# A change to a kernel

A Trainium2 kernel in raw Bass. Each change is traced through the code before it is run; then its result is given, and at the end why.

## The inputs

From the reference program:

~~~python
kernel_name = 'mk_adj_preln_d1_adj_r2_d8f14c'
_drawn_inputs = setup_inputs
def setup_inputs(seed: int=0):
    np.random.seed(seed)
    _w = jnp.asarray
    def _rec_inputs():
        import jax
        import jax.numpy as jnp
        _gk = jax.random.key(seed)
        x = -0.0005207 + 1.001 * jax.random.normal(jax.random.fold_in(_gk, 1), (4096, 128), jnp.float32)
        _a = jax.random.bernoulli(jax.random.fold_in(_gk, 2), 0.000488281, (4096, 4096))
        _a = jnp.logical_or(_a, jnp.swapaxes(_a, -1, -2))
        _a = jnp.logical_or(_a, jnp.eye(4096, dtype=bool))
        adj = _a.astype(jnp.int32)
        return (x, adj)
    x, adj = _rec_inputs()
    def _L0_gnn_setup():
        import jax, jax.numpy as jnp
        import numpy as np
        N = 4096
        D_IN = 128
        D_OUT = 128
        NEG_INF = -9000000000000000.0
        key = jax.random.key(seed)
        k1, k2, k3, k4 = jax.random.split(key, 4)
        node_features = jax.random.normal(k1, (N, D_IN), dtype=jnp.float32)
        adjacency_matrix = jax.random.randint(k2, (N, N), 0, 2, dtype=jnp.int32)
        W = jax.random.normal(k3, (D_OUT, D_IN), dtype=jnp.float32) / np.sqrt(D_IN)
        b_W = jnp.zeros((D_OUT,), dtype=jnp.float32)
        a_vec = jax.random.normal(k4, (2 * D_OUT,), dtype=jnp.float32) / np.sqrt(2 * D_OUT)
        b_a = jnp.zeros((1,), dtype=jnp.float32)
        return {'node_features': node_features, 'adjacency_matrix': adjacency_matrix, 'W': W, 'b_W': b_W, 'a_vec': a_vec, 'b_a': b_a}
    _L0_gnn_all = _L0_gnn_setup()
    _L0_gnn_in = {k: v for k, v in _L0_gnn_all.items() if k in ('W', 'b_W', 'a_vec', 'b_a')}
    del _L0_gnn_all
    return {'x': x, 'adj': adj, 'L0_gnn_W': _L0_gnn_in['W'], 'L0_gnn_b_W': _L0_gnn_in['b_W'], 'L0_gnn_a_vec': _L0_gnn_in['a_vec'], 'L0_gnn_b_a': _L0_gnn_in['b_a']}
def setup_inputs(seed=0):
    import zlib
    import numpy as np
    out = dict(_drawn_inputs(seed))
    spreads = {'L0_gnn_b_W': (0.0, 0.1)}
    factors = {}
    for name, (base, spread) in spreads.items():
        noise = np.random.default_rng([zlib.crc32(name.encode()), seed]).standard_normal(out[name].shape)
        drawn = base * np.exp(spread * noise) if base else spread * noise
        out[name] = jnp.asarray(drawn.astype(out[name].dtype))
    for name, factor in factors.items():
        out[name] = (out[name] * factor).astype(out[name].dtype)
    return out
~~~

## The kernel

This version passes the check below. Parts that the changes do not touch are left out, as marked.

~~~python
from contextlib import ExitStack
import concourse.bass as bass
from concourse import mybir
P = 128
ALU = mybir.AluOpType
ACT = mybir.ActivationFunctionType
F32 = mybir.dt.float32
I32 = mybir.dt.int32
BF16 = mybir.dt.bfloat16
F16 = mybir.dt.float16
AX_X = mybir.AxisListType.X
AX_XY = mybir.AxisListType.XY
RMAX = bass.bass_isa.ReduceOp.max
LN_EPS = 1e-5
SLOPE = 0.2
NEG_INF = -9e15
FEATURE_TOP = 256.0
WEIGHT_TOP = 128.0
LOW_SCALE = 2048.0
SPREAD_MAX = 15.0
def gat_layer_kernel(nc, x, adj, W, b_W, a_vec, b_a, out):
    N, DIN = x.shape
    DOUT = W.shape[0]
    assert DIN == P and DOUT == P and N % P == 0
    NT = N // P
    NF = DOUT + 1
    BT = 8
    BC = BT * P
    NB = N // BC
    QC = N // 2
    PER = 2
    NIT = NT // PER
    LEAD = 2
    AHEAD = 3
    CT = 4
    NCH = NT // CT
    STEPS = 8
    with ExitStack() as ctx:
        def sb(name, shape, dt):
            return ctx.enter_context(nc.sbuf_tensor(name, shape, dt))
        def sem(name):
            return ctx.enter_context(nc.semaphore(name))
        adj_sb = sb("adj_sb", [P, 2 * PER, QC], I32)
        sgn = sb("sgn", [P, PER, N], BF16)
        code = sb("code", [P, PER, N], BF16)
        t_row = sb("t_row", [P, N], F32)
        ct = sb("ct", [P, 4, BC], F16)
        dt_ = sb("dt_", [P, 4, BC], F16)
        U = sb("U", [P, NT, 2 * NF], F16)
        V = sb("V", [P, NT, 2 * NF], F16)
        H = sb("H", [P, NT, NF], F32)
        x_sb = sb("x_sb", [P, NT, DIN], F32)
        Z = sb("Z", [P, NT, NF], F32)
        hT = sb("hT", [P, CT * P * 2], F32)
        fin = sb("fin", [P, PER, 2, 2 * NF], F32)
        mix = sb("mix", [P, PER, 3, DOUT], F32)
        Wn = sb("Wn", [P, DIN], F32)
        WT = sb("WT", [P, DOUT + 2], F32)
        a_sb = sb("a_sb", [P, 2], F32)
        b_col = sb("b_col", [P, 1], F32)
        b_row = sb("b_row", [P, DOUT], F32)
        ba_row = sb("ba_row", [P, 1], F32)
        ident = sb("ident", [P, P], F32)
        identb = sb("identb", [P, P], BF16)
        ones = sb("ones", [P, P], F32)
        wa2 = sb("wa2", [P, P], F32)
        bbc = sb("bbc", [P, P], F32)
        stats = sb("stats", [P, NT, 6], F32)
        mv = sb("mv", [P, NT, 2], F32)
        rstd = sb("rstd", [P, 2, NT], F32)
        cc = sb("cc", [P, 2], F32)
        scol = sb("scol", [P, NT], F32)
        negs = sb("negs", [P, NT], F32)
        tcol = sb("tcol", [P, NT], F32)
        zz = sb("zz", [P, 4, NT], F32)
        ab = sb("ab", [P, 2, NT], F32)
        ew = sb("ew", [P, 4, NT], F32)
        tmx = sb("tmx", [P, 2, NCH], F32)
        tt = sb("tt", [P, 8], F32)
        gg = sb("gg", [P, 8], F32)
        den = sb("den", [P, NT], F32)
        rg = sb("rg", [P, NT], F32)
        low_unit = sb("low_unit", [P, DOUT], F32)
        rden = sb("rden", [P, NT], F32)
        bad = sb("bad", [P, NT + 4], F32)
        flag = sb("flag", [P, 1], I32)
# ... lines 87 to 94 stand in the diff
            return ps_t[:, i, :].bitcast(BF16)
        s_adj = [sem(f"s_adj{i}") for i in range(2 * PER)]
        s_x = [sem(f"s_x{i}") for i in range(NCH // 2)]
        s_w = sem("s_w")
        s_cst = sem("s_cst")
        s_bbc = sem("s_bbc")
        s_wsq = sem("s_wsq")
        s_wT = sem("s_wT")
        s_wTs = sem("s_wTs")
        s_wa = sem("s_wa")
        s_was = sem("s_was")
        s_dve = sem("s_dve")
        s_act = sem("s_act")
        s_pl = sem("s_pl")
        s_g = sem("s_g")
        s_var = sem("s_var")
        s_std = sem("s_std")
        s_xn = sem("s_xn")
        s_xT = sem("s_xT")
        s_hT = sem("s_hT")
        s_h = sem("s_h")
        s_hs = sem("s_hs")
        s_tr = sem("s_tr")
# ... lines 118 to 127 stand in the diff
        d_ready = sem("d_ready")
        c_ready = sem("c_ready")
        mm_done = sem("mm_done")
        fin_a = sem("fin_a")
# ... lines 132 to 151 left out
        adj_t = adj.rearrange("(g p) n -> p g n", p=P)
        x_t = x.rearrange("(g p) d -> p g d", p=P)
        out_t = out.rearrange("(g p) d -> p g d", p=P)
        def chained(eng, s):
            count = [0]
            def step(ins):
                count[0] += 1
                ins.then_inc(s, 1)
# ... lines 160 to 350 stand in the diff
                with eng.Fori(first, NIT - 1) as it:
                    body(it)
                body(NIT - 1)
            def past(eng, s, it, per, value):
                if isinstance(it, int):
                    if per * it + value > 0:
                        eng.wait_ge(s, per * it + value)
                else:
# ... lines 359 to 364 stand in the diff
                for k in range(PER):
                    for stage in stages:
                        back, at = divmod(finish_step(k, stage), PER * NB)
                        if at == n and not (isinstance(it, int) and it < back):
                            finish(it - back, k, stage)
            def finishes_after(stages, finish):
                for k in range(PER):
                    for stage in stages:
                        if finish_step(k, stage) >= PER * NB:
# ... lines 374 to 379 stand in the diff
                        past(sp, sgn_ready, it, 2 * PER, h + 1 - 2 * PER)
                        sp.dma_start(adj_sb[:, h:h + 1, :],
                                     adj_t[:, bass.ds(tile[h // 2], 1), (h % 2) * QC:(h % 2 + 1) * QC]
                                     ).then_inc(s_adj[h], 16)
                def store(it):
                    first = it * PER if isinstance(it, int) else sp.snap(it * PER)
                    past(sp, res_ready, it, PER, PER)
                    sp.dma_start(out_t[:, bass.ds(first, PER), :],
                                 Z[:, bass.ds(first, PER), 0:DOUT]).then_inc(s_out, 16)
                load(1)
                with sp.Fori(2, NIT) as it:
                    load(it)
                    store(it - 2)
                store(NIT - 2)
                store(NIT - 1)
# ... lines 395 to 400 stand in the diff
                    nc.scalar.activation(sgn[:, h // 2, (h % 2) * QC:(h % 2 + 1) * QC], adj_sb[:, h, :], ACT.Sign,
                                         bias=c_half[:, 0:1]).then_inc(sgn_ready, 1)
                def c_part(it, n):
                    past(act, d_ready, it, PER * NB, n + 1)
                    past(act, mm_done, it, PER * NB, n + 1 - 4)
                    nc.scalar.activation(ct[:, n % 4, :], tbank(n % 4), ACT.Relu,
                                         bias=c_one[:, 0:1]).then_inc(c_ready, 1)
                def finish(it, k, stage):
                    past(act, mm_done, it, PER * NB, NB * (k + 1))
# ... lines 410 to 431 stand in the diff
                    r = slice((n % NB) * BC, (n % NB + 1) * BC)
                    nc.vector.scalar_tensor_tensor(code[:, n // NB, r], t_row[:, r],
                                                   negs[:, bass.ds(it * PER + n // NB, 1)],
                                                   sgn[:, n // NB, r], ALU.is_gt, ALU.add).then_inc(code_ready, 1)
                def d_part(it, n):
                    past(dve, tp_ready, it, PER * NB, n + 1)
                    past(dve, mm_done, it, PER * NB, n + 1 - 4)
                    nc.vector.tensor_scalar(dt_[:, n % 4, :], tbank(n % 4), 1.0, None,
                                            ALU.is_equal).then_inc(d_ready, 1)
                def finish(it, k, stage):
                    g = bass.ds(it * PER + k, 1)
                    if stage == 1:
                        past(dve, fin_a, it, PER, k + 1)
                        nc.vector.scalar_tensor_tensor(fin[:, k, 1, :], ps_a[:, 2 * k + 1, 0:2 * NF],
                                                       ab[:, 1, g], fin[:, k, 0, :],
                                                       ALU.mult, ALU.add).then_inc(fin_b, 1)
                    elif stage == 2:
                        past(dve, fin_b, it, PER, k + 1)
                        nc.vector.scalar_tensor_tensor(den[:, g], fin[:, k, 1, 2 * NF - 1:2 * NF], 1.0 / LOW_SCALE,
                                                       fin[:, k, 1, DOUT:NF], ALU.mult, ALU.add).then_inc(s_den, 1)
                    elif stage == 3:
                        past(dve, s_den, it, PER, k + 1)
                        nc.vector.reciprocal(rden[:, g], den[:, g]).then_inc(s_rden, 1)
                    else:
# ... lines 456 to 472 stand in the diff
                dve.wait_ge(s_bad, 1)
                nc.vector.tensor_reduce(bad[:, NT + 1:NT + 2], bad[:, 0:NT + 1], AX_X, ALU.max).then_inc(s_bad, 1)
                dve.wait_ge(s_bad, 3)
# ... lines 476 to 481 stand in the diff
                        pool.wait_ge(fin_b, it * PER + k + 1)
                        nc.gpsimd.tensor_tensor(mix[:, k, 0, :], fin[:, k, 1, NF:2 * NF - 1], low_unit[:],
                                                ALU.mult).then_inc(p_low, 1)
                        pool.wait_ge(p_low, it * PER + k + 1)
                        nc.gpsimd.tensor_tensor(mix[:, k, 1, :], mix[:, k, 0, :],
                                                fin[:, k, 1, 0:DOUT], ALU.add).then_inc(p_sum, 1)
                        pool.wait_ge(p_sum, it * PER + k + 1)
                        pool.wait_ge(s_rg, it * PER + k + 1)
                        nc.gpsimd.tensor_tensor(mix[:, k, 2, :], mix[:, k, 1, :],
                                                rg[:, g].to_broadcast([P, DOUT]), ALU.mult).then_inc(p_att, 1)
                        pool.wait_ge(p_att, it * PER + k + 1)
                        nc.gpsimd.tensor_tensor(Z[:, g, 0:DOUT], mix[:, k, 2:3, :], x_sb[:, g, :],
                                                ALU.add).then_inc(res_ready, 1)
                pool.wait_ge(s_bad, 2)
                nc.gpsimd.partition_all_reduce(bad[:, NT + 2:NT + 3], bad[:, NT + 1:NT + 2], P,
                                               RMAX).then_inc(s_bad, 1)
            @block.tensor
            def _(pe):
                def transposes(it, n):
                    past(pe, code_ready, it, PER * NB, n + 1)
                    past(pe, c_ready, it, PER * NB, n + 1 - 4)
                    for j in range(BT):
                        col = (n % NB) * BC + j * P
                        ins = nc.tensor.transpose(tbank(n % 4)[:, j * P:(j + 1) * P],
                                                  code[:, n // NB, col:col + P], identb[:])
                    ins.then_inc(tp_ready, 1)
# ... lines 508 to 513 stand in the diff
                        jt = (n % NB) * BT + j
                        for m, (part, data) in enumerate(((ct, U), (dt_, V))):
# ... lines 516 to 531 stand in the diff
                      sgn[:, :, :].rearrange("p a n -> p (a n)").bitcast(F32)]
            conn, score, keep = halves
            pT = hT
            acc = ps_a[:, 0, 0:NF]
# ... lines 536 to 538 left out
            def _(pool):
                with pool.If(needed(pool) > 0):
                    with pool.Fori(0, NT) as g:
                        pool.dma_start(conn, adj_t[:, bass.ds(g, 1), :]).then_inc(g_adj, 16)
                        pool.wait_ge(g_res, g + 1)
                        pool.dma_start(out_t[:, bass.ds(g, 1), :], Z[:, bass.ds(g, 1), 0:DOUT]).then_inc(g_out, 16)
                        pool.wait_ge(g_out, g * 16 + 16)
            @block.vector
            def _(dve):
                with dve.If(needed(dve) > 0):
                    with dve.Fori(0, NT) as g:
                        g1 = bass.ds(g, 1)
                        done = [0]
                        def step(ins):
                            done[0] += 1
                            ins.then_inc(g_dve, 1)
                            dve.wait_ge(g_dve, g * STEPS + done[0])
# ... lines 556 to 563 left out
                        nc.vector.tensor_scalar(tt[:, 6:7], tt[:, 5:6], -1.0, None, ALU.mult).then_inc(g_sc, 1)
                        dve.wait_ge(g_mm, g * (NT // 4) + NT // 4)
                        step(nc.vector.reciprocal(rden[:, g1], den[:, g1]))
                        nc.vector.scalar_tensor_tensor(Z[:, g1, 0:DOUT], ps_a[:, 0:1, 0:DOUT], rden[:, g1],
                                                       x_sb[:, g1, :], ALU.mult, ALU.add).then_inc(g_res, 1)
                        assert done[0] == STEPS
            @block.scalar
            def _(act):
                with act.If(needed(act) > 0):
                    with act.Fori(0, NT) as g:
                        act.wait_ge(g_sc, g + 1)
                        nc.scalar.activation(keep, score, ACT.Exp, bias=tt[:, 6:7],
                                             accum_out=den[:, bass.ds(g, 1)]).then_inc(g_exp, 1)
                        for q in range(NT // 4):
                            act.wait_ge(g_tp, g * (NT // 4) + q + 1)
                            nc.scalar.activation(pT[:, 0:512], ps_t[:, 0, :], ACT.Copy).then_inc(g_ev, 1)
                            act.wait_ge(g_mm, g * (NT // 4) + q + 1)
# ... lines 581 to 612 left out
~~~

## The check

Each version is built for the chip and then run in the instruction-level simulator with its race detector on. The run must end, and the outputs must be finite and agree with the reference within bounds. A version can fail by a data race, a semaphore race, a deadlock, NaN or inf, wrong values, a read of memory that it has not written, or a refusal by the build. The simulator fills memory that was never written with NaN and refuses most reads of bytes that still belong to an earlier tile.

## Change 1, to the kernel above

~~~diff
--- before.py
+++ after.py
@@ -87,8 +87,12 @@
         c_half = sb("c_half", [P, 1], F32)
         c_one = sb("c_one", [P, 1], F32)
         c_eps = sb("c_eps", [P, 1], F32)
+        uf = sb("uf", [P, 2, CT, NF], F32)
+        wsq = uf[:, 0, 0, 0:DIN]
         vf = sb("vf", [P, 2, CT, NF], F32)
         vd = sb("vd", [P, 2, CT, NF], F32)
+        tx = sb("tx", [P, 2], F32)
+        warm = sb("warm", [P, 1], F32)
         ps_t = ctx.enter_context(nc.psum_tensor("ps_t", [P, 4, 512], F32))
         ps_a = ctx.enter_context(nc.psum_tensor("ps_a", [P, 4, 512], F32))
         def tbank(i):
@@ -118,10 +122,20 @@
         s_z = sem("s_z")
         s_T = sem("s_T")
         s_ew = sem("s_ew")
-        s_vf = [sem("s_uf"), sem("s_vf")]
-        s_hi = [sem("s_uhi"), sem("s_vhi")]
-        s_df = [sem("s_udf"), sem("s_vdf")]
-        s_lo = [sem("s_ulo"), sem("s_vlo")]
+        u_low = sem("u_low")
+        v_scaled = sem("v_scaled")
+        v_high = sem("v_high")
+        v_left = sem("v_left")
+        v_low = sem("v_low")
+        s_rs = sem("s_rs")
+        s_st = sem("s_st")
+        s_hd = sem("s_hd")
+        s_tp = sem("s_tp")
+        s_neg = sem("s_neg")
+        s_ex = sem("s_ex")
+        s_ab = sem("s_ab")
+        s_idb = sem("s_idb")
+        s_xb = sem("s_xb")
         sgn_ready = sem("sgn_ready")
         code_ready = sem("code_ready")
         tp_ready = sem("tp_ready")
@@ -160,191 +174,6 @@
                 eng.wait_ge(s, count[0])
             return step
         with nc.Block() as block:
-            @block.sync
-            def _(sp):
-                for c in range(0, NCH, 2):
-                    sp.dma_start(x_sb[:, c * CT:(c + 2) * CT, :],
-                                 x_t[:, c * CT:(c + 2) * CT, :]).then_inc(s_x[c // 2], 16)
-                for h in range(2 * PER):
-                    sp.dma_start(adj_sb[:, h, :],
-                                 adj_t[:, h // 2, (h % 2) * QC:(h % 2 + 1) * QC]).then_inc(s_adj[h], 16)
-            @block.gpsimd
-            def _(pool):
-                step = chained(pool, s_pl)
-                nc.gpsimd.memset(ones[:], 1.0)
-                step(nc.gpsimd.memset(ident[:], 0.0))
-                step(nc.gpsimd.affine_select(out=ident[:], in_=ident[:], compare_op=ALU.not_equal, fill=1.0,
-                                             base=0, pattern=[[-1, P]], channel_multiplier=1))
-                nc.gpsimd.memset(c_half[:], -0.5)
-                nc.gpsimd.memset(c_one[:], -1.0)
-                nc.gpsimd.memset(low_unit[:], 1.0 / LOW_SCALE)
-                nc.gpsimd.memset(c_eps[:], LN_EPS)
-                nc.gpsimd.tensor_copy(identb[:], ident[:]).then_inc(s_cst, 1)
-                pool.wait_ge(s_g, 1)
-                nc.gpsimd.partition_all_reduce(gg[:, 3:4], gg[:, 2:3], P, RMAX).then_inc(s_g, 1)
-                pool.wait_ge(s_ew, 2)
-                for c in range(NCH):
-                    r = slice(c * CT, (c + 1) * CT)
-                    if c >= 1:
-                        pool.wait_ge(s_lo[1], c)
-                    nc.gpsimd.tensor_tensor(vf[:, 1], H[:, r, :],
-                                            ew[:, 3, r].to_broadcast([P, CT, NF]), ALU.mult).then_inc(s_vf[1], 1)
-                    pool.wait_ge(s_hi[1], c + 1)
-                    nc.gpsimd.tensor_tensor(vd[:, 1], vf[:, 1], V[:, r, 0:NF], ALU.subtract).then_inc(s_df[1], 1)
-            @block.scalar
-            def _(act):
-                act.dma_start(Wn[:], W).then_inc(s_w, 16)
-                for k in range(2):
-                    act.dma_start(a_sb[:, k:k + 1], a_vec[k * P:(k + 1) * P].rearrange("(p a) -> p a", a=1)
-                                  ).then_inc(s_w, 16)
-                act.dma_start(b_col[:], b_W.rearrange("(p a) -> p a", a=1)).then_inc(s_w, 16)
-                act.dma_start(b_row[:], b_W.rearrange("(a n) -> a n", a=1).to_broadcast([P, 128])).then_inc(s_w, 16)
-                act.dma_start(ba_row[:], b_a.rearrange("(a n) -> a n", a=1).to_broadcast([P, 1])).then_inc(s_w, 16)
-                act.wait_ge(s_cst, 1)
-                act.wait_ge(s_wsq, 1)
-                nc.scalar.activation(gg[:, 1:2], gg[:, 0:1], ACT.Sqrt).then_inc(s_wsq, 1)
-                act.wait_ge(s_var, 1)
-                nc.scalar.activation(rstd[:, 0, :], mv[:, :, 1], ACT.Sqrt, bias=c_eps[:, 0:1]).then_inc(s_std, 1)
-                for c in range(NCH):
-                    act.wait_ge(s_xT, c + 1)
-                    if c >= 2:
-                        act.wait_ge(s_h, c - 1)
-                    nc.scalar.activation(hT[:, (c % 2) * 512:(c % 2) * 512 + 512], ps_t[:, c % 2, :],
-                                         ACT.Relu).then_inc(s_hT, 1)
-                    act.wait_ge(s_h, c + 1)
-                    act.wait_ge(s_was, 3)
-                    nc.scalar.activation(t_row[:, c * 512:(c + 1) * 512], ps_t[:, 2 + c % 2, :],
-                                         ACT.Identity, bias=cc[:, 1:2]).then_inc(s_tr, 1)
-                act.wait_ge(s_z, 1)
-                nc.scalar.activation(ew[:, 0, :], tcol[:], ACT.Exp, bias=tt[:, 2:3])
-                nc.scalar.activation(ew[:, 1, :], tcol[:], ACT.Exp, bias=tt[:, 3:4], scale=SLOPE)
-                nc.scalar.activation(ab[:, 0, :], zz[:, 1, :], ACT.Exp)
-                nc.scalar.activation(ab[:, 1, :], zz[:, 2, :], ACT.Exp).then_inc(s_z, 1)
-                for c in range(NCH):
-                    r = slice(c * CT, (c + 1) * CT)
-                    for k, dst in ((0, U), (1, V)):
-                        act.wait_ge(s_vf[k], c + 1)
-                        nc.scalar.activation(dst[:, r, 0:NF], vf[:, k], ACT.Copy).then_inc(s_hi[k], 1)
-                    for k, dst in ((0, U), (1, V)):
-                        act.wait_ge(s_df[k], c + 1)
-                        nc.scalar.activation(dst[:, r, NF:2 * NF], vd[:, k], ACT.Copy,
-                                             scale=LOW_SCALE).then_inc(s_lo[k], 1)
-            @block.vector
-            def _(dve):
-                step = chained(dve, s_dve)
-                dve.wait_ge(s_w, 96)
-                step(nc.vector.tensor_tensor(bbc[:], Wn[:], Wn[:], ALU.mult))
-                nc.vector.tensor_reduce(gg[:, 0:1], bbc[:], AX_X, ALU.add).then_inc(s_wsq, 1)
-                dve.wait_ge(s_wsq, 2)
-                step(nc.vector.scalar_tensor_tensor(gg[:, 4:5], b_col[:], -1.0, b_col[:], ALU.mult, ALU.max))
-                step(nc.vector.tensor_scalar(gg[:, 5:6], gg[:, 1:2], 1.01 * float(DIN) ** 0.5, 1e-30,
-                                             ALU.mult, ALU.max))
-                nc.vector.tensor_tensor(gg[:, 2:3], gg[:, 5:6], gg[:, 4:5], ALU.add).then_inc(s_g, 1)
-                dve.wait_ge(s_g, 2)
-                step(nc.vector.reciprocal(gg[:, 6:7], gg[:, 3:4]))
-                dve.wait_ge(s_cst, 1)
-                nc.vector.tensor_scalar(H[:, :, DOUT], ones[:, 0:NT], gg[:, 3:4], None, ALU.mult)
-                nc.vector.tensor_scalar(bbc[:], ones[:], b_col[:, 0:1], None, ALU.mult).then_inc(s_bbc, 1)
-                dve.wait_ge(s_wT, 1)
-                nc.vector.tensor_copy(WT[:, 0:DOUT], ps_a[:, 0, 0:DOUT]).then_inc(s_wTs, 1)
-                dve.wait_ge(s_wa, 1)
-                nc.vector.tensor_copy(WT[:, DOUT:DOUT + 2], ps_a[:, 1, 0:2]).then_inc(s_was, 1)
-                nc.vector.tensor_scalar(wa2[:], ones[:], ps_a[:, 1, 1:2], None, ALU.mult).then_inc(s_was, 1)
-                step(nc.vector.tensor_copy(cc[:], ps_a[:, 2, 0:2]))
-                nc.vector.tensor_tensor(cc[:, 0:1], cc[:, 0:1], ba_row[:], ALU.add).then_inc(s_was, 1)
-                for g in range(NT):
-                    if g % (2 * CT) == 0:
-                        dve.wait_ge(s_x[g // (2 * CT)], 16)
-                    last = nc.vector.bn_stats(stats[:, g, :], x_sb[:, g, :])
-                step(last)
-                for g in range(NT):
-                    last = nc.vector.bn_aggr(mv[:, g, :], stats[:, g, :])
-                last.then_inc(s_var, 1)
-                dve.wait_ge(s_std, 1)
-                step(nc.vector.reciprocal(rstd[:, 1, :], rstd[:, 0, :]))
-                def normalise(c):
-                    for g in range(c * CT, (c + 1) * CT):
-                        last = nc.vector.tensor_scalar(Z[:, g, 0:DIN], x_sb[:, g, :], mv[:, g, 0:1],
-                                                       rstd[:, 1, g:g + 1], ALU.subtract, ALU.mult)
-                    last.then_inc(s_xn, 1)
-                normalise(0)
-                normalise(1)
-                for c in range(NCH):
-                    if c + 2 < NCH:
-                        normalise(c + 2)
-                    k = 2 * (c % 2)
-                    dve.wait_ge(s_h, c + 1)
-                    for j in range(2):
-                        nc.vector.tensor_tensor(
-                            H[:, c * CT + 2 * j:c * CT + 2 * j + 2, 0:DOUT],
-                            ps_a[:, k + j, 0:260].rearrange("p (a n) -> p a n", a=2)[:, :, 0:DOUT],
-                            b_row[:].rearrange("p (a n) -> p a n", a=1).to_broadcast([P, 2, DOUT]), ALU.add)
-                    for j in range(2):
-                        r = slice(c * CT + 2 * j, c * CT + 2 * j + 2)
-                        v = ps_a[:, k + j, 0:260].rearrange("p (a n) -> p a n", a=2)
-                        nc.vector.tensor_scalar(scol[:, r], v[:, :, DOUT], cc[:, 0:1], None, ALU.add)
-                        last = nc.vector.tensor_scalar(tcol[:, r], v[:, :, DOUT + 1], cc[:, 1:2], None, ALU.add)
-                    last.then_inc(s_hs, 1)
-                    dve.wait_ge(s_tr, c + 1)
-                    nc.vector.tensor_reduce(tmx[:, 0, c:c + 1], t_row[:, c * 512:(c + 1) * 512], AX_X, ALU.max)
-                    last = nc.vector.tensor_reduce(tmx[:, 1, c:c + 1], t_row[:, c * 512:(c + 1) * 512], AX_X, ALU.min)
-                step(last)
-                nc.vector.tensor_reduce(tt[:, 0:1], tmx[:, 0, :], AX_X, ALU.max)
-                step(nc.vector.tensor_reduce(tt[:, 1:2], tmx[:, 1, :], AX_X, ALU.min))
-                nc.vector.tensor_scalar(tt[:, 2:3], tt[:, 0:1], -1.0, None, ALU.mult)
-                nc.vector.tensor_scalar(tt[:, 3:4], tt[:, 0:1], -SLOPE, None, ALU.mult)
-                nc.vector.tensor_tensor(tt[:, 4:5], tt[:, 0:1], tt[:, 1:2], ALU.subtract)
-                nc.vector.tensor_scalar(negs[:], scol[:], -1.0, None, ALU.mult)
-                step(nc.vector.tensor_scalar(zz[:, 0, :], scol[:], tt[:, 0:1], 1.0 - SLOPE, ALU.add, ALU.mult))
-                nc.vector.tensor_scalar(zz[:, 1, :], zz[:, 0, :], 0.0, None, ALU.min)
-                nc.vector.tensor_scalar(bad[:, NT:NT + 1], tt[:, 4:5], SPREAD_MAX, -1.0, ALU.is_le, ALU.mult)
-                nc.vector.tensor_scalar(zz[:, 2, :], zz[:, 0, :], -1.0, 0.0, ALU.mult, ALU.min).then_inc(s_z, 1)
-                dve.wait_ge(s_z, 2)
-                for k in range(2):
-                    nc.vector.tensor_scalar(ew[:, 2 + k, :], ew[:, k, :], gg[:, 6:7], FEATURE_TOP * WEIGHT_TOP,
-                                            ALU.mult, ALU.mult).then_inc(s_ew, 1)
-                dve.wait_ge(s_ew, 2)
-                for c in range(NCH):
-                    r = slice(c * CT, (c + 1) * CT)
-                    if c >= 1:
-                        dve.wait_ge(s_lo[0], c)
-                    nc.vector.tensor_tensor(vf[:, 0], H[:, r, :],
-                                            ew[:, 2, r].to_broadcast([P, CT, NF]), ALU.mult).then_inc(s_vf[0], 1)
-                    dve.wait_ge(s_hi[0], c + 1)
-                    nc.vector.tensor_tensor(vd[:, 0], vf[:, 0], U[:, r, 0:NF], ALU.subtract).then_inc(s_df[0], 1)
-            @block.tensor
-            def _(pe):
-                pe.wait_ge(s_cst, 1)
-                pe.wait_ge(s_w, 96)
-                nc.tensor.transpose(ps_a[:, 0, 0:P], Wn[:], ident[:]).then_inc(s_wT, 1)
-                pe.wait_ge(s_bbc, 1)
-                nc.tensor.matmul(ps_a[:, 1, 0:2], Wn[:], a_sb[:], start=True, stop=True)
-                nc.tensor.matmul(ps_a[:, 2, 0:2], bbc[:], a_sb[:], start=True, stop=True).then_inc(s_wa, 1)
-                pe.wait_ge(s_was, 3)
-                pe.wait_ge(s_wTs, 1)
-                def transposes(c):
-                    pe.wait_ge(s_xn, c + 1)
-                    if c >= 2:
-                        pe.wait_ge(s_hT, c - 1)
-                    for j in range(CT):
-                        last = nc.tensor.transpose(ps_t[:, c % 2, j * P:(j + 1) * P],
-                                                   Z[:, c * CT + j, 0:DIN], ident[:])
-                    last.then_inc(s_xT, 1)
-                transposes(0)
-                for c in range(NCH):
-                    if c + 1 < NCH:
-                        transposes(c + 1)
-                    pe.wait_ge(s_hT, c + 1)
-                    if c >= 2:
-                        pe.wait_ge(s_hs, c - 1)
-                        pe.wait_ge(s_tr, c - 1)
-                    h = hT[:, (c % 2) * 512:(c % 2) * 512 + 512]
-                    for j in range(CT):
-                        nc.tensor.matmul(ps_a[:, 2 * (c % 2) + j // 2, (j % 2) * 130:(j % 2) * 130 + 130],
-                                         h[:, j * P:(j + 1) * P], WT[:], start=(j % 2 == 0), stop=(j % 2 == 1),
-                                         skip_group_check=True)
-                    nc.tensor.matmul(ps_t[:, 2 + c % 2, :], wa2[:], h, start=True, stop=True).then_inc(s_h, 1)
-        with nc.Block() as block:
             def rounds(eng, body, first=1):
                 for it in range(first):
                     body(it)
@@ -359,6 +188,13 @@
                     eng.wait_ge(s, it * per + value)
             def last_round(it):
                 return isinstance(it, int) and it == NIT - 1
+            def hooked(step, before):
+                def body(it):
+                    for n in range(PER * NB):
+                        if isinstance(it, int) and it == 0 and n in before:
+                            before[n]()
+                        step(it, n)
+                return body
             def finish_step(k, stage):
                 return NB * (k + 1) + LEAD + stage
             def finishes(it, n, stages, finish):
@@ -374,6 +210,13 @@
                             finish(NIT - 1, k, stage)
             @block.sync
             def _(sp):
+                for c in range(NCH // 2):
+                    sp.dma_start(x_sb[:, 2 * c * CT:2 * (c + 1) * CT, :],
+                                 x_t[:, 2 * c * CT:2 * (c + 1) * CT, :]).then_inc(s_x[c], 16)
+                sp.wait_ge(s_w, 96)
+                for h in range(2 * PER):
+                    sp.dma_start(adj_sb[:, h, :],
+                                 adj_t[:, h // 2, (h % 2) * QC:(h % 2 + 1) * QC]).then_inc(s_adj[h], 16)
                 def load(it):
                     tile = [sp.snap(it * PER + k) if not isinstance(it, int) else it * PER + k for k in range(PER)]
                     for h in range(2 * PER):
@@ -395,6 +238,13 @@
                 sp.wait_ge(s_out, 16 * NIT)
             @block.scalar
             def _(act):
+                act.dma_start(Wn[:], W).then_inc(s_w, 16)
+                for k in range(2):
+                    act.dma_start(a_sb[:, k:k + 1], a_vec[k * P:(k + 1) * P].rearrange("(p a) -> p a", a=1)
+                                  ).then_inc(s_w, 16)
+                act.dma_start(b_col[:], b_W.rearrange("(p a) -> p a", a=1)).then_inc(s_w, 16)
+                act.dma_start(b_row[:], b_W.rearrange("(a n) -> a n", a=1).to_broadcast([P, DOUT])).then_inc(s_w, 16)
+                act.dma_start(ba_row[:], b_a.rearrange("(a n) -> a n", a=1).to_broadcast([P, 1])).then_inc(s_w, 16)
                 def signs(it, h):
                     past(act, s_adj[h], it, 16, 16)
                     past(act, code_ready, it, PER * NB, 2 * h + 2 - PER * NB)
@@ -410,22 +260,82 @@
                     past(act, res_ready, it, PER, k + 1 - PER)
                     nc.scalar.activation(fin[:, k, 0, :], ps_a[:, 2 * k, 0:2 * NF], ACT.Copy,
                                          scale=ab[:, 0, bass.ds(it * PER + k, 1)]).then_inc(fin_a, 1)
-                def body(it):
-                    for n in range(PER * NB):
-                        if n % 2 == 0:
-                            h = n // 2 + AHEAD
-                            if h < 2 * PER:
-                                signs(it, h)
-                            elif not last_round(it):
-                                signs(it + 1, h - 2 * PER)
-                        c_part(it, n)
-                        finishes(it, n, [0], finish)
-                for h in range(AHEAD):
-                    signs(0, h)
-                rounds(act, body, first=2)
+                def std(q):
+                    r = slice(2 * CT * q, 2 * CT * (q + 1))
+                    act.wait_ge(s_var, q + 1)
+                    nc.scalar.activation(rstd[:, 0, r], mv[:, r, 1], ACT.Sqrt, bias=c_eps[:, 0:1]).then_inc(s_std, 1)
+                def relu_chunk(c):
+                    act.wait_ge(s_xT, c + 1)
+                    if c >= 2:
+                        act.wait_ge(s_h, c - 1)
+                    nc.scalar.activation(hT[:, (c % 2) * 512:(c % 2) * 512 + 512], ps_t[:, c % 2, :],
+                                         ACT.Relu).then_inc(s_hT, 1)
+                def take_chunk(c):
+                    act.wait_ge(s_h, c + 1)
+                    if c == 0:
+                        act.wait_ge(s_was, 3)
+                    nc.scalar.activation(t_row[:, c * 512:(c + 1) * 512], ps_t[:, 2 + c % 2, :],
+                                         ACT.Identity, bias=cc[:, 1:2]).then_inc(s_tr, 1)
+                    act.wait_ge(s_st, c + 1)
+                    k = 2 * (c % 2)
+                    nc.scalar.activation(
+                        H[:, c * CT:(c + 1) * CT, 0:DOUT].rearrange("p (k a) n -> p k a n", k=2),
+                        ps_a[:, k:k + 2, 0:2 * (DOUT + 2)].rearrange("p k (a n) -> p k a n", a=2)[:, :, :, 0:DOUT],
+                        ACT.Copy).then_inc(s_hs, 1)
+                def high(c):
+                    act.wait_ge(v_scaled, c + 1)
+                    nc.scalar.activation(V[:, c * CT:(c + 1) * CT, 0:NF], vf[:, c % 2], ACT.Copy).then_inc(v_high, 1)
+                def low(c):
+                    act.wait_ge(v_left, c + 1)
+                    nc.scalar.activation(V[:, c * CT:(c + 1) * CT, NF:2 * NF], vd[:, c % 2], ACT.Copy,
+                                         scale=LOW_SCALE).then_inc(v_low, 1)
+                act.wait_ge(s_cst, 1)
+                act.wait_ge(s_wsq, 1)
+                nc.scalar.activation(gg[:, 1:2], gg[:, 0:1], ACT.Sqrt).then_inc(s_wsq, 1)
+                std(0)
+                relu_chunk(0)
+                std(1)
+                for c in range(NCH):
+                    if c + 1 < NCH:
+                        relu_chunk(c + 1)
+                    take_chunk(c)
+                    if c < 2:
+                        std(c + 2)
+                    if c == 2:
+                        nc.scalar.activation(warm[:], c_half[:], ACT.Exp)
+                    if c in (3, 5):
+                        signs(0, c // 2 - 1)
+                signs(0, 2)
+                def weights():
+                    act.wait_ge(s_T, 1)
+                    nc.scalar.activation(ew[:, 0, :], tcol[:], ACT.Exp, bias=tt[:, 2:3]).then_inc(s_ex, 1)
+                    nc.scalar.activation(ew[:, 1, :], tcol[:], ACT.Exp, bias=tt[:, 3:4], scale=SLOPE).then_inc(s_ex, 1)
+                    act.wait_ge(s_z, 1)
+                    nc.scalar.activation(ab[:, 0, :], zz[:, 1, :], ACT.Exp)
+                    nc.scalar.activation(ab[:, 1, :], zz[:, 2, :], ACT.Exp).then_inc(s_ab, 1)
+                def split_v(*pieces):
+                    for kind, c in pieces:
+                        kind(c)
+                before = {
+                    2: lambda: (weights(), split_v((high, 0), (high, 1), (low, 0))),
+                    3: lambda: split_v((high, 2), (low, 1), (high, 3), (low, 2), (high, 4), (low, 3)),
+                    4: lambda: split_v((high, 5), (low, 4), (high, 6), (low, 5)),
+                    5: lambda: split_v((high, 7), (low, 6), (low, 7)),
+                }
+                def step(it, n):
+                    if n % 2 == 0:
+                        h = n // 2 + AHEAD
+                        if h < 2 * PER:
+                            signs(it, h)
+                        elif not last_round(it):
+                            signs(it + 1, h - 2 * PER)
+                    c_part(it, n)
+                    finishes(it, n, [0], finish)
+                rounds(act, hooked(step, before), first=2)
                 finishes_after([0], finish)
             @block.vector
             def _(dve):
+                step_ = chained(dve, s_dve)
                 def codes(it, n):
                     past(dve, sgn_ready, it, 2 * PER, n // 2 + 1)
                     past(dve, tp_ready, it, PER * NB, n + 1 - PER * NB)
@@ -456,17 +366,95 @@
                         past(dve, s_rden, it, PER, k + 1)
                         nc.vector.tensor_scalar(rg[:, g], rden[:, g], gg[:, 3:4], None,
                                                 ALU.mult).then_inc(s_rg, 1)
-                def body(it):
-                    for n in range(PER * NB):
-                        if n + LEAD < PER * NB:
-                            codes(it, n + LEAD)
-                        elif not last_round(it):
-                            codes(it + 1, n + LEAD - PER * NB)
-                        d_part(it, n)
-                        finishes(it, n, [1, 2, 3, 4], finish)
+                def statistics(q):
+                    dve.wait_ge(s_x[q], 16)
+                    for g in range(2 * CT * q, 2 * CT * (q + 1)):
+                        last = nc.vector.bn_stats(stats[:, g, :], x_sb[:, g, :])
+                    step_(last)
+                    for g in range(2 * CT * q, 2 * CT * (q + 1)):
+                        last = nc.vector.bn_aggr(mv[:, g, :], stats[:, g, :])
+                    last.then_inc(s_var, 1)
+                def inverse(q):
+                    r = slice(2 * CT * q, 2 * CT * (q + 1))
+                    dve.wait_ge(s_std, q + 1)
+                    nc.vector.reciprocal(rstd[:, 1, r], rstd[:, 0, r]).then_inc(s_rs, 1)
+                def s_and_t(c):
+                    k = 2 * (c % 2)
+                    r = slice(c * CT, (c + 1) * CT)
+                    v = ps_a[:, k:k + 2, 0:2 * (DOUT + 2)].rearrange("p k (a n) -> p k a n", a=2)
+                    dve.wait_ge(s_h, c + 1)
+                    nc.vector.tensor_scalar(scol[:, r].rearrange("p (k a) -> p k a", k=2), v[:, :, :, DOUT],
+                                            cc[:, 0:1], None, ALU.add)
+                    nc.vector.tensor_scalar(tcol[:, r].rearrange("p (k a) -> p k a", k=2), v[:, :, :, DOUT + 1],
+                                            cc[:, 1:2], None, ALU.add).then_inc(s_st, 1)
+                def split_u(c):
+                    r = slice(c * CT, (c + 1) * CT)
+                    step_(nc.vector.tensor_tensor(uf[:, 0], H[:, r, :],
+                                                  ew[:, 2, r].to_broadcast([P, CT, NF]), ALU.mult))
+                    step_(nc.vector.tensor_copy(U[:, r, 0:NF], uf[:, 0]))
+                    if c >= 1:
+                        dve.wait_ge(u_low, c)
+                    step_(nc.vector.tensor_tensor(uf[:, 1], uf[:, 0], U[:, r, 0:NF], ALU.subtract))
+                    nc.vector.tensor_scalar(U[:, r, NF:2 * NF], uf[:, 1], LOW_SCALE, None, ALU.mult).then_inc(u_low, 1)
+                dve.wait_ge(s_w, 96)
+                step_(nc.vector.tensor_tensor(wsq, Wn[:], Wn[:], ALU.mult))
+                nc.vector.tensor_reduce(gg[:, 0:1], wsq, AX_X, ALU.add).then_inc(s_wsq, 1)
+                dve.wait_ge(s_cst, 1)
+                nc.vector.tensor_scalar(bbc[:], ones[:], b_col[:, 0:1], None, ALU.mult).then_inc(s_bbc, 1)
+                statistics(0)
+                inverse(0)
+                dve.wait_ge(s_wsq, 2)
+                nc.vector.tensor_scalar(gg[:, 2:3], gg[:, 1:2], 1.01 * float(DIN) ** 0.5, 1e-30,
+                                        ALU.mult, ALU.max).then_inc(s_g, 1)
+                dve.wait_ge(s_wT, 1)
+                nc.vector.tensor_copy(WT[:, 0:DOUT], ps_a[:, 0, 0:DOUT]).then_inc(s_wTs, 1)
+                dve.wait_ge(s_wa, 1)
+                nc.vector.tensor_copy(WT[:, DOUT:DOUT + 2], ps_a[:, 1, 0:2]).then_inc(s_was, 1)
+                nc.vector.tensor_scalar(wa2[:], ones[:], ps_a[:, 1, 1:2], None, ALU.mult).then_inc(s_was, 1)
+                step_(nc.vector.tensor_copy(cc[:], ps_a[:, 2, 0:2]))
+                nc.vector.tensor_tensor(cc[:, 0:1], cc[:, 0:1], ba_row[:], ALU.add).then_inc(s_was, 1)
+                dve.wait_ge(s_was, 3)
+                for q in range(1, NCH // 2):
+                    statistics(q)
+                    inverse(q)
+                    s_and_t(q - 1)
+                dve.wait_ge(s_g, 2)
+                step_(nc.vector.reciprocal(gg[:, 6:7], gg[:, 3:4]))
+                nc.vector.tensor_scalar(H[:, :, DOUT], ones[:, 0:NT], gg[:, 3:4], None, ALU.mult).then_inc(s_hd, 1)
+                for c in range(NCH // 2 - 1, NCH):
+                    s_and_t(c)
+                dve.wait_ge(s_st, NCH)
+                nc.vector.tensor_reduce(tt[:, 0:1], tcol[:], AX_X, ALU.max)
+                nc.vector.tensor_reduce(tt[:, 1:2], tcol[:], AX_X, ALU.min, negate=True).then_inc(s_tp, 1)
+                nc.vector.tensor_scalar(negs[:], scol[:], -1.0, None, ALU.mult).then_inc(s_neg, 1)
+                dve.wait_ge(s_tp, 2)
+                nc.vector.tensor_scalar(tt[:, 2:3], tx[:, 0:1], -1.0, None, ALU.mult)
+                nc.vector.tensor_scalar(tt[:, 3:4], tx[:, 0:1], -SLOPE, None, ALU.mult).then_inc(s_T, 1)
+                nc.vector.tensor_tensor(tt[:, 4:5], tx[:, 0:1], tx[:, 1:2], ALU.add)
+                step_(nc.vector.tensor_scalar(zz[:, 0, :], scol[:], tx[:, 0:1], 1.0 - SLOPE, ALU.add, ALU.mult))
+                nc.vector.tensor_scalar(zz[:, 1, :], zz[:, 0, :], 0.0, None, ALU.min)
+                nc.vector.tensor_scalar(bad[:, NT:NT + 1], tt[:, 4:5], SPREAD_MAX, -1.0, ALU.is_le, ALU.mult)
+                nc.vector.tensor_scalar(zz[:, 2, :], zz[:, 0, :], -1.0, 0.0, ALU.mult, ALU.min).then_inc(s_z, 1)
+                for k in range(2):
+                    dve.wait_ge(s_ex, k + 1)
+                    nc.vector.tensor_scalar(ew[:, 2 + k, :], ew[:, k, :], gg[:, 6:7], FEATURE_TOP * WEIGHT_TOP,
+                                            ALU.mult, ALU.mult).then_inc(s_ew, 1)
+                dve.wait_ge(s_ew, 2)
+                dve.wait_ge(s_hd, 1)
+                dve.wait_ge(s_hs, NCH)
+                dve.wait_ge(s_neg, 1)
+                dve.wait_ge(s_tr, NCH)
+                def step(it, n):
+                    if n + LEAD < PER * NB:
+                        codes(it, n + LEAD)
+                    elif not last_round(it):
+                        codes(it + 1, n + LEAD - PER * NB)
+                    d_part(it, n)
+                    finishes(it, n, [1, 2, 3, 4], finish)
+                before = {n: lambda n=n: (split_u(2 * n - 4), split_u(2 * n - 3)) for n in range(2, 2 + NCH // 2)}
                 for n in range(LEAD):
                     codes(0, n)
-                rounds(dve, body)
+                rounds(dve, hooked(step, before))
                 finishes_after([1, 2, 3, 4], finish)
                 dve.wait_ge(s_den, NT)
                 nc.vector.tensor_scalar(bad[:, 0:NT], den[:], 0.0, -1.0, ALU.is_gt, ALU.mult).then_inc(s_bad, 1)
@@ -476,6 +464,58 @@
                 nc.vector.tensor_scalar(flag[:], bad[:, NT + 2:NT + 3], 1.0, None, ALU.add).then_inc(s_flag, 1)
             @block.gpsimd
             def _(pool):
+                step = chained(pool, s_pl)
+                nc.gpsimd.memset(ones[:], 1.0)
+                nc.gpsimd.memset(c_half[:], -0.5)
+                nc.gpsimd.memset(c_one[:], -1.0)
+                nc.gpsimd.memset(c_eps[:], LN_EPS)
+                step(nc.gpsimd.memset(ident[:], 0.0))
+                nc.gpsimd.affine_select(out=ident[:], in_=ident[:], compare_op=ALU.not_equal, fill=1.0,
+                                        base=0, pattern=[[-1, P]], channel_multiplier=1).then_inc(s_cst, 1)
+                pool.wait_ge(s_cst, 1)
+                nc.gpsimd.tensor_copy(identb[:], ident[:]).then_inc(s_idb, 1)
+                nc.gpsimd.memset(low_unit[:], 1.0 / LOW_SCALE).then_inc(s_idb, 1)
+                def normalise(c):
+                    for g in range(c * CT, (c + 1) * CT):
+                        last = nc.gpsimd.tensor_scalar(Z[:, g, 0:DIN], x_sb[:, g, :], mv[:, g, 0:1],
+                                                       rstd[:, 1, g:g + 1], ALU.subtract, ALU.mult)
+                    last.then_inc(s_xn, 1)
+                for q in range(NCH // 2):
+                    pool.wait_ge(s_rs, q + 1)
+                    normalise(2 * q)
+                    normalise(2 * q + 1)
+                    if q == 0:
+                        pool.wait_ge(s_g, 1)
+                        nc.gpsimd.partition_all_reduce(gg[:, 3:4], gg[:, 2:3], P, RMAX).then_inc(s_g, 1)
+                        pool.wait_ge(s_w, 96)
+                pool.wait_ge(s_xn, NCH)
+                for q in range(NCH // 2):
+                    r = slice(2 * CT * q, 2 * CT * (q + 1))
+                    nc.gpsimd.tensor_tensor(x_sb[:, r, :], x_sb[:, r, :],
+                                            b_row[:].rearrange("p (a n) -> p a n", a=1).to_broadcast([P, 2 * CT, DIN]),
+                                            ALU.add).then_inc(s_xb, 1)
+                pool.wait_ge(s_tp, 1)
+                nc.gpsimd.partition_all_reduce(tx[:], tt[:, 0:2], P, RMAX).then_inc(s_tp, 1)
+                def scale_v(c):
+                    r = slice(c * CT, (c + 1) * CT)
+                    nc.gpsimd.tensor_tensor(vf[:, c % 2], H[:, r, :],
+                                            ew[:, 3, r].to_broadcast([P, CT, NF]), ALU.mult).then_inc(v_scaled, 1)
+                def left_v(c):
+                    pool.wait_ge(v_high, c + 1)
+                    if c >= 2:
+                        pool.wait_ge(v_low, c - 1)
+                    nc.gpsimd.tensor_tensor(vd[:, c % 2], vf[:, c % 2], V[:, c * CT:(c + 1) * CT, 0:NF],
+                                            ALU.subtract).then_inc(v_left, 1)
+                pool.wait_ge(s_ew, 2)
+                pool.wait_ge(s_hd, 1)
+                pool.wait_ge(s_hs, NCH)
+                scale_v(0)
+                for c in range(NCH):
+                    if c + 1 < NCH:
+                        scale_v(c + 1)
+                    left_v(c)
+                pool.wait_ge(s_idb, 2)
+                pool.wait_ge(s_xb, NCH // 2)
                 with pool.Fori(0, NIT) as it:
                     for k in range(PER):
                         g = bass.ds(it * PER + k, 1)
@@ -508,6 +548,9 @@
                 def products(it, n):
                     k = n // NB
                     past(pe, c_ready, it, PER * NB, n + 1)
+                    if isinstance(it, int) and it == 0 and n < NB:
+                        pe.wait_ge(u_low, 2 * n + 2)
+                        pe.wait_ge(v_low, 2 * n + 2)
                     if n % NB == 0:
                         past(pe, fin_b, it, PER, k + 1 - PER)
                     for j in range(BT):
@@ -516,16 +559,49 @@
                             ins = nc.tensor.matmul(ps_a[:, 2 * k + m, 0:2 * NF], part[:, n % 4, j * P:(j + 1) * P],
                                                    data[:, jt, :], start=(jt == 0), stop=(jt == NT - 1))
                     ins.then_inc(mm_done, 1)
-                def body(it):
-                    for n in range(PER * NB):
-                        if n + LEAD < PER * NB:
-                            transposes(it, n + LEAD)
-                        elif not last_round(it):
-                            transposes(it + 1, n + LEAD - PER * NB)
-                        products(it, n)
+                pe.wait_ge(s_cst, 1)
+                pe.wait_ge(s_w, 96)
+                nc.tensor.transpose(ps_a[:, 0, 0:P], Wn[:], ident[:]).then_inc(s_wT, 1)
+                pe.wait_ge(s_bbc, 1)
+                nc.tensor.matmul(ps_a[:, 1, 0:2], Wn[:], a_sb[:], start=True, stop=True)
+                nc.tensor.matmul(ps_a[:, 2, 0:2], bbc[:], a_sb[:], start=True, stop=True).then_inc(s_wa, 1)
+                def turn_chunk(c):
+                    pe.wait_ge(s_xn, c + 1)
+                    if c >= 2:
+                        pe.wait_ge(s_hT, c - 1)
+                    for j in range(CT):
+                        last = nc.tensor.transpose(ps_t[:, c % 2, j * P:(j + 1) * P],
+                                                   Z[:, c * CT + j, 0:DIN], ident[:])
+                    last.then_inc(s_xT, 1)
+                turn_chunk(0)
+                pe.wait_ge(s_was, 3)
+                pe.wait_ge(s_wTs, 1)
+                for c in range(NCH):
+                    if c + 1 < NCH:
+                        turn_chunk(c + 1)
+                    pe.wait_ge(s_hT, c + 1)
+                    if c >= 2:
+                        pe.wait_ge(s_hs, c - 1)
+                        pe.wait_ge(s_tr, c - 1)
+                    h = hT[:, (c % 2) * 512:(c % 2) * 512 + 512]
+                    for j in range(CT):
+                        at = (j % 2) * (DOUT + 2)
+                        nc.tensor.matmul(ps_a[:, 2 * (c % 2) + j // 2, at:at + DOUT + 2],
+                                         h[:, j * P:(j + 1) * P], WT[:], start=(j % 2 == 0), stop=(j % 2 == 1),
+                                         skip_group_check=True)
+                    nc.tensor.matmul(ps_t[:, 2 + c % 2, :], wa2[:], h, start=True, stop=True).then_inc(s_h, 1)
+                pe.wait_ge(s_idb, 2)
+                pe.wait_ge(s_tr, NCH)
+                pe.wait_ge(s_hs, NCH)
+                def step(it, n):
+                    if n + LEAD < PER * NB:
+                        transposes(it, n + LEAD)
+                    elif not last_round(it):
+                        transposes(it + 1, n + LEAD - PER * NB)
+                    products(it, n)
                 for n in range(LEAD):
                     transposes(0, n)
-                rounds(pe, body)
+                rounds(pe, hooked(step, {}))
         with nc.Block() as block:
             halves = [adj_sb[:, 0:2, :].rearrange("p a n -> p (a n)"),
                       adj_sb[:, 2:4, :].rearrange("p a n -> p (a n)").bitcast(F32),
~~~

### Trace

1. The diff, hunk by hunk.
 - SBUF: `uf`, `wsq` (a view of `uf`), `tx`, `warm` are added.
 - Semaphores: the paired `s_vf/s_hi/s_df/s_lo` go; `u_low`, `v_*`, `s_rs`, `s_st`, `s_hd`, `s_tp`, `s_neg`, `s_ex`, `s_ab`, `s_idb`, `s_xb` come.
 - The first Block is deleted, and its work moves into the main Block, so the boundary between them goes.
 - `hooked` runs extra closures before chosen steps n of round 0.
 - sync: loads of `x_sb`, then `adj_sb` after `s_w`.
 - scalar: weight DMAs, `std`, `relu_chunk`, `take_chunk` (`t_row`, `H`), then `weights` and `split_v` inside hooks.
 - vector: statistics, `s_and_t`, the maxima, `ew`, with `split_u` in hooks.
 - gpsimd: constants, `normalise`, bias added into `x_sb`, all-reduces, scaling for V.
 - tensor: the chunk transposes and matmuls precede the rounds; `products` gains waits on `u_low` and `v_low`.

2. Sizes: N=4096, NT=32, NB=4, PER=2, PER*NB=8, NCH=8, LEAD=2, AHEAD=3, NIT=16.
 Space in bytes per partition: `adj_sb` 32768; `sgn`, `code`, `t_row` 49152; `ct`, `dt_` 16384; `U`, `V`, `H`, `Z` 66048; `x_sb` 16384; `hT` 4096; `fin` 4128; `mix` 3072. Together these are 192032.
 The seven 512-byte tensors, `WT` and `identb` add 4360. The small columns add 3652. `vf`, `vd`, `uf` add 12384. The total is 212428.
 The Trainium skill's SBUF page gives about 208 KiB usable, 212992 bytes. Rounding each tensor up to 32 bytes adds about 308 bytes, for 212736. On this sum it fits, narrowly.

3. Start of the chain. gpsimd ends its constants with `.then_inc(s_cst, 1)`. vector passes `dve.wait_ge(s_w, 96)`, increments `s_wsq` to 1, writes `bbc`, and runs `statistics(0)`, taking `s_var` to 1. It then waits in `inverse(0)` for `s_std` 1.
 Does scalar reach `std(0)`? It waits `s_cst` 1 and `s_wsq` 1, both given, writes `gg[:, 1:2]` (`s_wsq` 2) and runs `std(0)`. That closes it. `s_rs` 1 then lets gpsimd normalise chunks 0 and 1, taking `s_xn` to 2.

4. The chunk pipeline. tensor runs `turn_chunk(0)`, waits `s_was` 3 and `s_wTs` 1 (vector supplies both after `s_g`), then runs `turn_chunk(1)` and the matmuls of chunk 0, taking `s_h` to 1.
 vector at q=1 needs `s_std` 2. scalar gives `std(1)` right after `relu_chunk(0)`, which needs only `s_xT` 1. `s_and_t(0)` gives `s_st` 1, so `take_chunk(0)` completes and `std(2)` follows. vector at q=2 needs exactly that.
 At q=3, `std(3)` follows `take_chunk(1)`, which needs `s_st` 2 from q=2. No cycle here. Chunks 3 to 7 come from `range(NCH // 2 - 1, NCH)`, so every `s_st` value up to 8 appears.

5. PSUM banks in that pipeline. Could vector and scalar read one `ps_a` bank together? `act.wait_ge(s_st, c + 1)` precedes the H copy, so vector has finished. Could tensor overwrite a bank early? For c=2 it waits `s_hs` 1 and `s_tr` 1, and `s_hs` follows `s_st` on scalar. For the switch to the rounds, tensor waits `s_tr` 8 and `s_hs` 8. That closes it.

6. The maxima. `tt[:, 1:2]` holds the negated minimum, so one max all-reduce into `tx` yields both, and `tt[:, 4:5]` becomes a sum. gpsimd waits `s_tp` 1, which vector posts; gpsimd posts 2 and vector waits 2. Before that, gpsimd needs `s_xn` 8, its own count, and `s_rs` 4. Nothing there waits on the rounds.
 The in-place add to `x_sb` follows `s_xn` 8, and all `bn_stats` reads precede `s_rs` 4.
 The bias leaves H and enters the residual. Normalised attention weights sum to one, so the value is kept.

7. scalar after chunk 7. `signs(0, 0)` and `signs(0, 1)` ran at c=3 and c=5, `signs(0, 2)` follows the loop, and then `rounds(act, hooked(step, before), first=2)` starts. The keys of `before` are 2, 3, 4 and 5, and `hooked` calls `before[n]()` only when n equals a key. So `weights()` is issued after `step(0, 0)` and `step(0, 1)`.
 `step(0, 0)`: n=0, h=3, so `signs(0, 3)` is issued, which needs `s_adj[3]` at 16. Then `c_part(0, 0)` begins with `past(act, d_ready, it, PER * NB, n + 1)`. With it=0 the printed body of `past` gives 8*0+1=1, which is above 0, so `eng.wait_ge(s, 1)` is issued. scalar stops until `d_ready` reaches 1.

8. Who supplies `d_ready` 1? The only printed increment is in `d_part`: `ALU.is_equal).then_inc(d_ready, 1)`. It is called from vector's `step(it, n)`, reached through `rounds(dve, hooked(step, before))`.
 Is any part of vector's straight-line code ahead of that held by scalar's hook? After `s_z` vector runs:
 `for k in range(2): dve.wait_ge(s_ex, k + 1)`.
 This is at the level of the engine's body, outside any closure and before `def step`. `s_ex` is incremented in two places, both in scalar's `weights()`: the Exp into `ew[:, 0, :]` and the Exp into `ew[:, 1, :]`.

9. The cycle follows with real values. vector waits for `s_ex` 1 with `d_ready` at 0. scalar waits for `d_ready` 1 at n=0 of round 0, while the instructions that raise `s_ex` lie in its queue before step n=2. Each engine takes its own stream in order, and the Trainium skill's PSUM page calls the scalar and vector queues strict FIFO, so neither can reach past its wait.
 Could the hooks be emitted earlier? `hooked` loops `for n in range(PER * NB)` and calls `step(it, n)` after `before[n]`, so key 2 comes third. Could another increment of `d_ready` exist in the left-out lines? `d_ready` counts exactly one per `d_part`, since `c_part` waits for 8*it+n+1; an extra early one would let scalar read a bank before vector had compared it.

10. The other engines at that point. gpsimd stands at `pool.wait_ge(s_ew, 2)`, which needs vector. tensor waits in `transposes(0, 0)` for `code_ready` 1, which vector posts only from `codes(0, 0)`, after the same waits. sync has issued its first loads; `load(1)` waits for `sgn_ready` 1, which is available, and the later loads wait on the rounds. No engine can release the pair.

11. Remaining places. `ab` is written at hook 2 and read at n=6 behind `mm_done`, so it would be ordered. `uf` is reused by `split_u` behind `step_`. `vd` is reused behind `v_low` c-1. `products(0, 0)` needs `u_low` 2 and `v_low` 2, raised at hooks 2 and 3, ahead of `c_part(0, 4)`, which is the first `c_part` needing `mm_done`; that would not lock. These accesses are not what stops the run.

12. Ranking. One fault is certain on every schedule: scalar's `c_part(0, 0)` waits for vector's first `d_part`, while vector's code ahead of `d_part` waits for `s_ex`, which scalar raises only two steps later. No race or wrong value found ranks ahead of it, and the space sum fits. The forecast is a deadlock at the start of round 0.

Verdict before the run: it deadlocks (chance of passing: 3 in 100).

### Result

The version deadlocked.

~~~text
DeadlockException: Deadlock detected!
simulate(): machine quiescent with 51 timeline(s) still parked — deadlock:
  core 0 I-1046: parked on SemWait { wait: SyncWait { sync_type: semaphore, id: 130, ant_name: Some("s_ew"), wait_mode: sem_ge_imm, wait_value: Some(2), wait_reg: None }, receive_overhead_ns: 8 }
  core 0 I-1264: parked on SemWait { wait: SyncWait { sync_type: semaphore, id: 146, ant_name: Some("code_ready"), wait_mode: sem_ge_imm, wait_value: Some(1), wait_reg: None }, receive_overhead_ns: 29 }
~~~

## Trying a fix

Steps 8 to 10 found it: the parked waits are gpsimd's `s_ew` 2 and tensor's `code_ready` 1, both behind vector's `s_ex` wait. The `ew` scaling has to stand at vector's hook 2, facing scalar's `weights()`, so that both engines keep the overlap.

~~~diff
--- before.py
+++ after.py
@@ -436,9 +436,10 @@
                 nc.vector.tensor_scalar(bad[:, NT:NT + 1], tt[:, 4:5], SPREAD_MAX, -1.0, ALU.is_le, ALU.mult)
                 nc.vector.tensor_scalar(zz[:, 2, :], zz[:, 0, :], -1.0, 0.0, ALU.mult, ALU.min).then_inc(s_z, 1)
-                for k in range(2):
-                    dve.wait_ge(s_ex, k + 1)
-                    nc.vector.tensor_scalar(ew[:, 2 + k, :], ew[:, k, :], gg[:, 6:7], FEATURE_TOP * WEIGHT_TOP,
-                                            ALU.mult, ALU.mult).then_inc(s_ew, 1)
-                dve.wait_ge(s_ew, 2)
+                def scale_weights():
+                    for k in range(2):
+                        dve.wait_ge(s_ex, k + 1)
+                        nc.vector.tensor_scalar(ew[:, 2 + k, :], ew[:, k, :], gg[:, 6:7], FEATURE_TOP * WEIGHT_TOP,
+                                                ALU.mult, ALU.mult).then_inc(s_ew, 1)
+                    dve.wait_ge(s_ew, 2)
                 dve.wait_ge(s_hd, 1)
                 dve.wait_ge(s_hs, NCH)
@@ -453,4 +454,5 @@
                     finishes(it, n, [1, 2, 3, 4], finish)
                 before = {n: lambda n=n: (split_u(2 * n - 4), split_u(2 * n - 3)) for n in range(2, 2 + NCH // 2)}
+                before[2] = lambda: (scale_weights(), split_u(0), split_u(1))
                 for n in range(LEAD):
                     codes(0, n)
~~~

Vector now reaches `codes` and `d_part` 0 and 1 without `s_ex`; scalar then runs `weights()` and vector scales `ew` ahead of `split_u(0)`. `products(0, 0)` needs `u_low` 2 and `v_low` 2, given at hooks 2 and 3, where scalar and vector need at most `tp_ready` 3, which precedes that product. Counts and space stay the same. The remaining risk is a race or a wrong value in round 0 that the deadlock hid; none was found. Chance of passing: 83 in 100.

The patched version failed with a data race.

~~~text
RaceCondition: Single-core race (core 0)
WRITE(vf) without proper synchronization with prior op READ(vf) which is Pool instruction #58, but this WRITE is only synchronized with Pool instructions through #56.
Prior Instruction I-1050 :  PL TensorTensor wait:S[v_high]>=1 out=[dt.float32@vd_set:[[1032, 128], [1, 516]]] in=[dt.float32@vf_set:[[1032, 128], [1, 516]], dt.float16@V_set:[[8256, 128], [258, 4], [1, 129]]] op=AluOpType.subtract  update:S[v_left]++1
Current Instruction I-1051 :  PL TensorTensor out=[dt.float32@vf_set:[[1032, 128], [1, 516]]] in=[dt.float32@H_set+1032:[[4128, 128], [1, 516]], dt.float32@ew_set+104:[[128, 128], [1, 4], [0, 129]]] op=AluOpType.mult  update:S[v_scaled]++1
~~~

### A second try, on top of the first

The first fault is gone: scalar reached `high(0)`, which raises `v_high` to 1, and a second fault that the deadlock hid now shows. The message names the prior READ, I-1050, `left_v(0)`, and the WRITE, I-1051, `scale_v(2)`. Both touch `vf[:, 0]`, since `c % 2` is 0 for each. The loop issues `scale_v(0)`, `scale_v(1)`, `left_v(0)`, `scale_v(2)`. The wait on `v_high` 1 covers scalar's read of that half, yet nothing covers gpsimd's own read of it in `left_v(0)`. The change set this off by placing `scale_v(c + 1)` directly behind `left_v(c - 1)` over two halves. A repair can supply a wait for `left_v(c - 2)` before `scale_v(c)`: `v_left` at `c - 1`. The same slip recurs for every c from 2 to 7. `vd` has `v_low`, and `uf` has `step_` and `u_low`.

~~~diff
--- before.py
+++ after.py
@@ -501,4 +501,6 @@
                 def scale_v(c):
                     r = slice(c * CT, (c + 1) * CT)
+                    if c >= 2:
+                        pool.wait_ge(v_left, c - 1)
                     nc.gpsimd.tensor_tensor(vf[:, c % 2], H[:, r, :],
                                             ew[:, 3, r].to_broadcast([P, CT, NF]), ALU.mult).then_inc(v_scaled, 1)
~~~

`left_v(c - 2)` is the instruction issued just before `scale_v(c)` and raises `v_left` to `c - 1`, so the wait covers the read and adds no cycle. Only gpsimd increments `v_left`, so its counts and scalar's waits keep their values. Space is unchanged. `x_sb` and `Z` are rewritten behind `s_xn` 8, and `ab` is read behind `mm_done`. What remains is a race or a wrong value later in the rounds, or a dependence on a left-out line. Chance of passing: 84 in 100.

The patched version passed the check.

The run confirms that both faults are gone from the simulated program; the patched version was not run on a chip. The patch cures the cycle and orders each rewrite of `vf`. The first try says that the `ew` scaling has to stand at vector's hook 2, which is too strict. Calling `weights()` before scalar's `rounds` would likewise break the cycle by the code.

## Why change 1 failed

Each engine has one instruction stream, as the Trainium skill's architecture page states, so a blocked wait holds what follows it. No wait may precede an increment that its own release needs. Before the change, the first Block finished all the Exp work before any round began. A chip would hang too.

The second fault has its own rule: in the race detector, issue order on gpsimd does not cover its own earlier read of a buffer that it rewrites; a counted completion or an explicit drain has to. Before the change, `pool.wait_ge(s_lo[1], c)` gave that, since scalar raised `s_lo[1]` only after waiting for gpsimd's subtract through `s_df[1]`. Both instructions give each Q7 core the same partitions, and a core finishes its share of one before it starts the next, so nothing shown here establishes that a chip would meet this second fault.

The trace in hindsight. The forecast was right, by the real cause. Steps 7 to 9 decided it, and step 10 placed gpsimd and tensor where the message shows them. Step 3 is wrong in a detail: gpsimd does not end its constants at `s_cst`, since `identb` and `low_unit` are written after it and counted by `s_idb`; the cycle does not depend on this.

Step 11 is true in what it states but does not clear every buffer: it lists `uf` and `vd` but never tests `vf`. The run of the first try showed the race there, and the patched version adds the wait on `v_left`.

The space total in step 2 rests on tensors it could read; the build got as far as the simulator, so the space doubt is settled.

To carry over. When one engine's setup is moved into hooks inside its main loop, check for each hook that no step issued before it waits on an engine that needs the hook's own increments first. Then check every rotating buffer for a counted wait that orders the rewrite, directly or through another engine, after its last readers; the detector asks this, or an explicit drain, for the writing engine's own reads too.
